# A change to a kernel

A Trainium2 kernel in Tile for eight cores. Each change is traced through the code before it is run; then its result is given, and at the end why.

## The inputs

From the reference program:

~~~python
kernel_name = 'mk_decoder_preln_d1_seqx_r8_6ad89b'
~~~

The reference program's inputs, by name, type and shape, before any split over the cores:

~~~text
x: bfloat16 [16, 128, 256]
ctx_2048: bfloat16 [16, 128, 256]
L0_attn_q_a_w: bfloat16 [256, 192]
L0_attn_q_a_ln_w: bfloat16 [192]
L0_attn_q_b_w: bfloat16 [192, 6144]
L0_attn_kv_a_w: bfloat16 [256, 128]
L0_attn_kv_a_ln_w: bfloat16 [64]
L0_attn_kv_b_w: bfloat16 [64, 8192]
L0_attn_o_w: bfloat16 [4096, 256]
L0_xattn_time_decay: bfloat16 [256]
L0_xattn_time_first: bfloat16 [256]
L0_ffn_Wr: bfloat16 [256, 8]
L0_ffn_Wg: bfloat16 [8, 256, 176]
L0_ffn_Wu: bfloat16 [8, 256, 176]
L0_ffn_Wd: bfloat16 [8, 176, 256]
L0_ffn_Sg: bfloat16 [256, 704]
L0_ffn_Su: bfloat16 [256, 704]
L0_ffn_Sd: bfloat16 [704, 256]
L0_ffn_Wsg: bfloat16 [256, 1]
~~~

## The kernel

This version passes the check below.

~~~python
import numpy as np
import ml_dtypes
from concourse import mybir
import concourse.bass as bass
F32 = mybir.dt.float32
BF16 = mybir.dt.bfloat16
ACT = mybir.ActivationFunctionType
ALU = mybir.AluOpType
AX = mybir.AxisListType
GROUPS = [list(range(8))]
NEG = -1.0e30
A8 = ("core_a", "core_b", "hbm")
def input_shard_spec():
    return {
        "x": (A8, None, None),
        "ctx_2048": (A8, None, None),
        "L0_attn_q_b_w": (None, A8),
        "L0_attn_kv_b_w": (None, A8),
        "L0_attn_o_w": (A8, None),
    }
def _tables():
    t = np.arange(128, dtype=np.float64)
    inv = 1.0 / 10000.0 ** (np.arange(0, 64, 2, dtype=np.float64) / 64)
    ang = t[:, None] * inv[None, :]
    cos, sin = np.cos(ang), np.sin(ang)
    f32 = np.concatenate([np.eye(128), cos, cos, -sin, sin], axis=1).astype(np.float32)
    bf = np.concatenate([np.eye(128), np.tile(cos.T, (4, 1)), np.tile(sin.T, (4, 1))], axis=1)
    sel = np.zeros((9, 17 * 128))
    for f in range(1408):
        sel[f // 176, f] = 0.5
    sel[8, 1408:2112] = 0.5
    return f32, bf.astype(ml_dtypes.bfloat16), sel.astype(ml_dtypes.bfloat16)
def kernel(tc, ins, outs):
    nc = tc.nc
    out = outs[0]
    g = lambda n: ins["L0_" + n][tuple(slice(None) for _ in ins["L0_" + n].shape)]
    tabf_np, tabb_np, sel_np = _tables()
    tabf_d = nc.inline_tensor(tabf_np, name="tabf")
    tabb_d = nc.inline_tensor(tabb_np, name="tabb")
    sel_d = nc.inline_tensor(sel_np, name="seltab")
    with (
        tc.sbuf_pool(name="w", bufs=1) as W,
        tc.sbuf_pool(name="s1", bufs=1) as S1,
        tc.sbuf_pool(name="s2", bufs=2) as S2,
        tc.sbuf_pool(name="s3", bufs=3) as S3,
        tc.sbuf_pool(name="s4", bufs=4) as S4,
        tc.psum_pool(name="psc", bufs=4) as PSC,
        tc.psum_pool(name="ppt", bufs=1) as PPT,
        tc.psum_pool(name="ppo", bufs=1) as PPO,
        tc.psum_pool(name="pmm", bufs=2) as PMM,
    ):
        def mmt(shape, dt=F32):
            return PMM.tile(shape, dt, tag="mm", name="mm")
        def sct(shape, dt=F32):
            return PSC.tile(shape, dt, tag="sc", name="sc")
        allR = W.tile([128, 8, 2, 4, 64], BF16, name="allR")
        allL = W.tile([128, 8, 2, 4, 64], BF16, name="allL")
        allV = W.tile([128, 8, 2, 256], BF16, name="allV")
        qaT = W.tile([128, 2, 2, 128], BF16, name="qaT")
        nc.vector.memset(allR[96:128], 0.0)
        nc.gpsimd.memset(allL[96:128, 0:4], 0.0)
        nc.vector.memset(allL[96:128, 4:8], 0.0)
        nc.vector.memset(qaT[96:128], 0.0)
        mhalf = W.tile([128, 4], F32, name="mhalf")
        nc.gpsimd.memset(mhalf[:], -0.5)
        one4 = W.tile([128, 4], F32, name="one4")
        nc.gpsimd.memset(one4[:], 1.0)
        warm_ = W.tile([128, 4], F32, name="warmpow")
        nc.gpsimd.tensor_tensor(out=warm_[:], in0=one4[:], in1=mhalf[:], op=ALU.pow)
        with tc.block(schedule_with_timeline_sim=True):
            qb = W.tile([96, 2, 768], BF16, name="qb")
            kvb = W.tile([64, 4, 256], BF16, name="kvb")
            ow = W.tile([128, 4, 256], BF16, name="ow")
            tabb = W.tile([128, 384], BF16, name="tabb")
            tabf = W.tile([128, 256], F32, name="tabf")
            xs = W.tile([128, 2, 256], BF16, name="xs")
            wa = W.tile([128, 2, 320], BF16, name="wa")
            nc.sync.dma_start(out=xs[:], in_=ins["x"][:, :, :].rearrange("b t c -> t b c"))
            nc.scalar.dma_start(out=tabb[:], in_=tabb_d[:, :])
            nc.sync.dma_start(out=qb[:], in_=g("attn_q_b_w").rearrange("(k p) n -> p k n", p=96))
            nc.scalar.dma_start(out=kvb[:], in_=g("attn_kv_b_w").rearrange("r (h n) -> r h n", h=4))
            nc.sync.dma_start(out=wa[:, :, 0:192], in_=g("attn_q_a_w").rearrange("(p k) n -> p k n", k=2))
            nc.scalar.dma_start(out=wa[:, :, 192:320], in_=g("attn_kv_a_w").rearrange("(p k) n -> p k n", k=2))
            nc.scalar.dma_start(out=ow[:], in_=g("attn_o_w").rearrange("(h p) n -> p h n", p=128))
            nc.sync.dma_start(out=tabf[:], in_=tabf_d[:, :])
            qln = W.tile([96, 2], BF16, name="qln")
            nc.sync.dma_start(out=qln[:], in_=g("attn_q_a_ln_w").rearrange("(k p) -> p k", p=96), allow_slow_non_contiguous=True)
            kln = W.tile([128, 64], BF16, name="kln")
            nc.scalar.dma_start(out=kln[:], in_=g("attn_kv_a_ln_w").unsqueeze(0).to_broadcast([128, 64]))
            cx = W.tile([128, 2, 256], BF16, name="cx")
            nc.sync.dma_start(out=cx[:], in_=ins["ctx_2048"][:, :, :].rearrange("b t c -> t b c"))
            tdb = W.tile([128, 2, 2], BF16, name="tdb")
            nc.scalar.dma_start(out=tdb[:, 0, :], in_=g("xattn_time_decay").rearrange("(p k) -> p k", k=2))
            nc.scalar.dma_start(out=tdb[:, 1, :], in_=g("xattn_time_first").rearrange("(p k) -> p k", k=2))
            wr = W.tile([128, 2, 9], BF16, name="wr")
            nc.sync.dma_start(out=wr[:, :, 0:8], in_=g("ffn_Wr").rearrange("(p k) n -> p k n", k=2), allow_slow_non_contiguous=True)
            nc.sync.dma_start(out=wr[:, :, 8:9], in_=g("ffn_Wsg").rearrange("(p k) n -> p k n", k=2), allow_slow_non_contiguous=True)
            sel = W.tile([128, 17, 128], BF16, name="sel")
            wg = W.tile([128, 2, 2176], BF16, name="wg")
            wu = W.tile([128, 2, 2176], BF16, name="wu")
            wd = W.tile([128, 17, 256], BF16, name="wd")
            def load_ffn(after):
                ds = []
                for (dst, rt, sh) in ((wg, "ffn_Wg", "ffn_Sg"), (wu, "ffn_Wu", "ffn_Su")):
                    for k in range(2):
                        ds.append(nc.sync.dma_start(
                            out=dst[:, k, 0:1408].rearrange("p (e f) -> p e f", e=8),
                            in_=g(rt).rearrange("e (p k) f -> k p e f", k=2)[k],
                        ))
                    ds.append(nc.sync.dma_start(out=dst[:, :, 1408:2112], in_=g(sh).rearrange("(p k) f -> p k f", k=2)))
                ds.append(nc.sync.dma_start(out=wd[:, 0:11, :], in_=g("ffn_Wd").rearrange("e f n -> (e f) n").rearrange("(j p) n -> p j n", p=128)))
                ds.append(nc.sync.dma_start(out=wd[:, 11:16, :], in_=g("ffn_Sd")[0:640, :].rearrange("(j p) n -> p j n", p=128)))
                ds.append(nc.sync.dma_start(out=wd[0:64, 16, :], in_=g("ffn_Sd")[640:704, :]))
                for d in ds:
                    tc.add_manual_dep(d.ins, after.ins.name, mybir.DependencyInfo(mybir.DependencyClass.Sync, mybir.DependencyReason.DATA), reason="weights after the exchange")
            identb = tabb[:, 0:128]
            cosT = tabb[:, 128:256]
            sinT = tabb[:, 256:384]
            identf = tabf[:, 0:128]
            cosK = tabf[:, 128:192]
            sinK = tabf[:, 192:256]
            def after(inst, dep):
                tc.add_manual_dep(inst.ins, dep.ins.name, mybir.DependencyInfo(mybir.DependencyClass.NoSync, mybir.DependencyReason.DATA), reason="order")
            def rsq(dst, src, eps, n, nm):
                tmp = S1.tile([128, 4], F32, name="rsqtmp" + nm)
                nc.gpsimd.tensor_scalar(out=tmp[:, 0:n], in0=src, scalar1=eps, scalar2=None, op0=ALU.add)
                return nc.gpsimd.tensor_tensor(out=dst, in0=tmp[:, 0:n], in1=mhalf[:, 0:n], op=ALU.pow)
            def layernorm(src, dst, nm):
                st = S1.tile([128, 6], F32, name="st_" + nm)
                nc.vector.bn_stats(out=st[:], in_=src)
                mv = S1.tile([128, 2], F32, name="mv_" + nm)
                nc.vector.bn_aggr(out=mv[:], in_=st[:])
                rs = S1.tile([128, 1], F32, name="rs_" + nm)
                rsq(rs[:], mv[:, 1:2], 1e-5, 1, nm)
                nmr = S1.tile([128, 1], F32, name="nmr_" + nm)
                nc.gpsimd.tensor_scalar(out=nmr[:], in0=mv[:, 0:1], scalar1=rs[:], scalar2=-1.0, op0=ALU.mult, op1=ALU.mult)
                nc.scalar.activation(dst, src, ACT.Identity, scale=rs[:], bias=nmr[:])
            def warm(src, n):
                pw_ = PPO.tile([128, 256], F32, tag="po", name="po")
                for _ in range(n):
                    nc.tensor.matmul(pw_[:], lhsT=identb, rhs=src, start=True, stop=True)
            CK = W.tile([128, 2, 65], BF16, name="CK")
            KT = W.tile([128, 2, 3, 128], BF16, name="KT")
            vT = W.tile([128, 2, 2, 128], F32, name="vT")
            qlnf = W.tile([96, 2], F32, name="qlnf")
            kd = W.tile([128, 2, 3, 2, 64], BF16, name="kdA")
            sc = W.tile([128, 2, 2], F32, name="sclA")
            ss = W.tile([128, 2, 2], F32, name="ssA")
            pqs = [None, None]
            def norm_x(b):
                st = W.tile([128, 6], F32, name="stA%d" % b)
                mv = W.tile([128, 2], F32, name="mvA%d" % b)
                rs = W.tile([128, 1], F32, name="rsA%d" % b)
                nc.vector.bn_stats(out=st[:], in_=xs[:, b, :])
                nc.vector.bn_aggr(out=mv[:], in_=st[:])
                rsq(rs[:], mv[:, 1:2], 1e-5, 1, "A%d" % b)
                xn = W.tile([128, 256], BF16, name="xnA%d" % b)
                nc.vector.tensor_scalar(out=xn[:], in0=xs[:, b, :], scalar1=mv[:, 0:1], scalar2=rs[:], op0=ALU.subtract, op1=ALU.mult)
                return xn
            def make_q(b, xn):
                pt = sct([128, 2, 128], BF16)
                for k in range(2):
                    nc.tensor.transpose(pt[:, k, :], xn[:, k::2], identb)
                xnT = W.tile([128, 2, 128], BF16, name="xnT%d" % b)
                nc.vector.tensor_copy(xnT[:], pt[:])
                pq = sct([128, 320])
                pqs[b] = pq
                for k in range(2):
                    nc.tensor.matmul(pq[:], lhsT=xnT[:, k, :], rhs=wa[:, k, :], start=(k == 0), stop=(k == 1))
                junk = S2.tile([128, 192], BF16, name="junk")
                nc.scalar.activation(junk[:], pq[:, 0:192], ACT.Square, scale=192.0 ** -0.5, accum_out=ss[:, b, 0:1])
                rsq(sc[:, b, 0:1], ss[:, b, 0:1], 1e-6, 1, "B%d" % b)
                junk = S2.tile([128, 192], BF16, name="junk")
                nc.scalar.activation(junk[:, 0:64], pq[:, 192:256], ACT.Square, scale=0.125, accum_out=ss[:, b, 1:2])
                if b == 0:
                    nc.vector.tensor_scalar(out=qlnf[:], in0=qln[:], scalar1=192.0 ** -0.5, scalar2=None, op0=ALU.mult)
                qa = W.tile([128, 192], BF16, name="qaA%d" % b)
                nc.scalar.activation(qa[:], pq[:, 0:192], ACT.Copy, scale=sc[:, b, 0:1])
                ptq = sct([96, 2, 128], BF16)
                for k in range(2):
                    nc.tensor.transpose(ptq[:, k, :], qa[:, 96 * k:96 * k + 96], identb)
                nc.scalar.activation(qaT[0:96, 0, b, :], ptq[:, 0, :], ACT.Copy, scale=qlnf[:, 0:1])
                return nc.vector.tensor_scalar(out=qaT[0:96, 1, b, :], in0=ptq[:, 1, :], scalar1=qlnf[:, 1:2], scalar2=None, op0=ALU.mult), xnT
            def make_k(b):
                pq = pqs[b]
                rsq(sc[:, b, 1:2], ss[:, b, 1:2], 1e-6, 1, "C%d" % b)
                r1 = S2.tile([128, 64], F32, name="r1")
                r2 = S2.tile([128, 64], F32, name="r2")
                nc.vector.tensor_tensor(out=r1[:], in0=pq[:, 256:320], in1=cosK, op=ALU.mult)
                nc.vector.tensor_tensor(out=r2[:, 0:32], in0=pq[:, 288:320], in1=sinK[:, 0:32], op=ALU.mult)
                nc.vector.tensor_tensor(out=r2[:, 32:64], in0=pq[:, 256:288], in1=sinK[:, 32:64], op=ALU.mult)
                nc.vector.tensor_tensor(out=kd[:, b, 1, 0, :], in0=r1[:], in1=r2[:], op=ALU.add)
                nc.vector.tensor_copy(kd[:, b, 2, 0, 0:32], kd[:, b, 1, 0, 32:64])
                nc.vector.tensor_scalar(out=kd[:, b, 2, 0, 32:64], in0=kd[:, b, 1, 0, 0:32], scalar1=-1.0, scalar2=None, op0=ALU.mult)
                nc.vector.scalar_tensor_tensor(out=kd[:, b, 0, 0, :], in0=pq[:, 192:256], scalar=sc[:, b, 1:2], in1=kln[:], op0=ALU.mult, op1=ALU.mult)
                nc.vector.tensor_copy(kd[:, b, :, 1, :], kd[:, b, :, 0, :])
                cp = nc.gpsimd.tensor_copy(CK[:, b, 0:64], kd[:, b, 0, 0, :])
                pt = PPT.tile([128, 3, 128], BF16, tag="pt", name="pt")
                for j in range(3):
                    nc.tensor.transpose(pt[:, j, :], kd[:, b, j, :, :].rearrange("p a d -> p (a d)"), identb)
                return nc.vector.tensor_copy(KT[:, b, :, :], pt[:]), cp
            xn0 = norm_x(0)
            mineR = W.tile([96, 2, 4, 64], BF16, name="mineR")
            mineL = W.tile([96, 2, 4, 64], BF16, name="mineL")
            mineV = W.tile([128, 2, 256], BF16, name="mineV")
            qT = W.tile([128, 4, 2, 96], BF16, name="qT")
            kvT = W.tile([128, 2, 4, 64], BF16, name="kvT")
            qb4 = qb[:].rearrange("p k (h n) -> p k h n", h=4)
            nc.vector.tensor_copy(mineR[:], qb4[:, :, :, 128:192])
            _, xnT0 = make_q(0, xn0)
            ps = sct([128, 4, 2, 96], BF16)
            for h in range(4):
                for k in range(2):
                    nc.tensor.transpose(ps[:, h, k, :], qb[:, k, h * 192:h * 192 + 128], identb[0:96, 0:96])
            nc.vector.tensor_copy(qT[:], ps[:])
            ps = sct([128, 2, 4, 64], BF16)
            for h in range(4):
                for v in range(2):
                    nc.tensor.transpose(ps[:, v, h, :], kvb[:, h, v * 128:v * 128 + 128], identb[0:64, 0:64])
            nc.vector.tensor_copy(kvT[:], ps[:])
            pw = mmt([96, 2, 4, 64])
            for h in range(4):
                for k in range(2):
                    nc.tensor.matmul(pw[:, k, h, :], lhsT=qT[:, h, k, :], rhs=kvT[:, 0, h, :], start=True, stop=True)
            nc.vector.tensor_copy(mineL[:], pw[:])
            pv = mmt([128, 2, 256])
            for h in range(4):
                r0 = 64 * (h % 2)
                nc.tensor.matmul(pv[r0:r0 + 64, h // 2, :], lhsT=kvT[:, 1, h, :], rhs=ow[:, h, :], start=True, stop=True)
            nc.scalar.copy(mineV[:], pv[:])
            fl = lambda t, p: t.rearrange(p)
            with tc.collective(replica_groups=GROUPS, shared_outs=[allR[:], allL[:], allV[:]], sems=3) as cc:
                sems = cc.sems
                incs = []
                for (dst, src, p, sem) in ((allR[0:96], mineR, "k h n", sems[0]), (allL[0:96], mineL, "k h n", sems[1]), (allV[:], mineV, "k n", sems[2])):
                    incs.append(cc.remote_dma_broadcast_einops(
                        dst.rearrange("p r %s -> p r (%s)" % (p, p)), src[:].rearrange("p %s -> p (%s)" % (p, p)),
                        remote_sem=sem, repeat="R p f -> S p R f"))
                for (dst, sem, inc) in zip((allR, allL, allV), sems, incs):
                    cc.wait_inc(sem, inc, acquire=[dst[:]])
            xn1 = norm_x(1)
            Qlat = W.tile([128, 2, 16, 128], BF16, name="Qlat")
            Qc = W.tile([128, 2, 16, 128], BF16, name="Qc")
            Qs = W.tile([128, 2, 16, 128], BF16, name="Qs")
            RC = W.tile([128, 2, 32], F32, name="RC")
            def proj(dst, src, b, gi):
                for i in range(4):
                    R, hp = 2 * gi + i // 2, i % 2
                    for k in range(2):
                        nc.tensor.matmul(
                            dst[:, i, :], lhsT=src[:, R, k, 2 * hp:2 * hp + 2, :].rearrange("p h n -> p (h n)"), rhs=qaT[:, k, b, :],
                            start=(k == 0), stop=(k == 1))
            def prj(b, gi):
                pX = sct([128, 4, 128])
                proj(pX, allR, b, gi)
                if gi % 2 or b:
                    src = S2.tile([128, 4, 128], BF16, name="X")
                    nc.scalar.copy(src[:], pX[:])
                else:
                    src = pX
                for (dst, tab) in ((Qc, cosT), (Qs, sinT)):
                    nc.vector.tensor_tensor(
                        out=dst[:, b, 4 * gi:4 * gi + 4, :], in0=src[:], in1=tab.unsqueeze(1).to_broadcast([128, 4, 128]), op=ALU.mult)
                pL = mmt([128, 4, 128])
                proj(pL, allL, b, gi)
                nc.scalar.copy(Qlat[:, b, 4 * gi:4 * gi + 4, :], pL[:])
            oT = W.tile([128, 2, 16, 128], BF16, name="oT")
            PTs, ons = {}, {}
            def scores(b, gi):
                sps = [sct([128, 4, 128]) for _ in range(2)]
                for j, Qx in enumerate((Qlat, Qc, Qs)):
                    for par in range(2):
                        r0 = 64 * par
                        nc.tensor.matmul(sps[par][:], lhsT=KT[r0:r0 + 64, b, j, :], rhs=Qx[r0:r0 + 64, b, 4 * gi:4 * gi + 4, :],
                                         start=(j == 0), stop=(j == 2))
                for par in range(2):
                    PT = S4.tile([128, 4, 128], BF16, name="PT")
                    nc.scalar.activation(PT[:], sps[par][:], ACT.Exp)
                    nc.gpsimd.affine_select(out=PT[:], in_=PT[:], pattern=[[0, 4], [1, 128]], base=0, channel_multiplier=-1, compare_op=ALU.is_ge, fill=0.0)
                    PTs[b, gi, par] = PT
            def pv_(b, gi):
                on = S3.tile([128, 4, 2, 64], BF16, name="on")
                ons[b, gi] = on
                for par in range(2):
                    PT = PTs[b, gi, par]
                    po = mmt([128, 4, 65])
                    for i in range(4):
                        nc.tensor.matmul(po[:, i, :], lhsT=PT[:, i, :], rhs=CK[:, b, :], start=True, stop=True)
                    rc = RC[:, b, gi * 8 + par * 4:gi * 8 + par * 4 + 4]
                    nc.vector.reciprocal(rc, po[:, :, 64])
                    nc.vector.tensor_tensor(out=on[:, :, par, :], in0=po[:, :, 0:64], in1=rc.unsqueeze(2).to_broadcast([128, 4, 64]), op=ALU.mult)
            def otr(b, gi):
                on = ons[b, gi]
                pt = PPT.tile([128, 4, 128], BF16, tag="pt", name="pt")
                for i in range(4):
                    nc.tensor.transpose(pt[:, i, :], on[:, i, :, :].rearrange("p a d -> p (a d)"), identb)
                if b == 0:
                    nc.vector.tensor_copy(oT[:, b, 4 * gi:4 * gi + 4, :], pt[:])
                else:
                    nc.scalar.copy(oT[:, b, 4 * gi:4 * gi + 4, :], pt[:])
            warm(xnT0[:].rearrange("p k t -> p (k t)"), 10)
            prj(0, 0)
            anchor_k, anchor_p = make_k(0)
            prj(0, 1)
            last, _ = make_q(1, xn1)
            load_ffn(last)
            anchor_k, anchor_p = make_k(1)
            nc.gpsimd.memset(CK[:, :, 64:65], 1.0)
            pt = sct([128, 2, 2, 128], BF16)
            for b in range(2):
                for k in range(2):
                    nc.tensor.transpose(pt[:, b, k, :], cx[:, b, k::2], identb)
            nc.scalar.copy(vT[:], pt[:])
            after(nc.gpsimd.memset(sel[:], 0.0), anchor_p)
            nc.scalar.dma_start(out=sel[0:9], in_=sel_d[:, :].rearrange("e (j f) -> e j f", j=17))
            after(nc.gpsimd.memset(wg[:, :, 2112:2176], 0.0), anchor_p)
            after(nc.gpsimd.memset(wu[:, :, 2112:2176], 0.0), anchor_p)
            after(nc.gpsimd.memset(wd[64:128, 16, :], 0.0), anchor_p)
            tdf = W.tile([128, 2, 2], F32, name="tdf")
            after(nc.vector.tensor_copy(tdf[:], tdb[:]), anchor_k)
            wrf = W.tile([128, 2, 9], F32, name="wrf")
            after(nc.vector.tensor_copy(wrf[:], wr[:]), anchor_k)
            wdec = W.tile([128, 2], F32, name="wdec")
            nc.scalar.activation(wdec[:], tdf[:, 0, :], ACT.Exp)
            nc.vector.tensor_scalar(out=wdec[:], in0=wdec[:], scalar1=-1.0, scalar2=None, op0=ALU.mult)
            xn2T = W.tile([128, 2, 2, 128], BF16, name="xn2T")
            x2 = W.tile([128, 2, 256], F32, name="x2")
            CT = W.tile([128, 2, 128], BF16, name="CT")
            C9s = [W.tile([128, 128], BF16, name="C9_%d" % b) for b in range(2)]
            for b in range(2):
                after(nc.gpsimd.memset(C9s[b][:], 0.0), anchor_p)
            def post(b):
                def bnk(shape, dt=F32):
                    if b == 0:
                        return PPO.tile(shape, dt, tag="po", name="po")
                    return PPT.tile(shape, dt, tag="pt", name="pt")
                pp = bnk([128, 256])
                for pr in range(16):
                    nc.tensor.matmul(pp[:], lhsT=oT[:, b, pr, :], rhs=allV[:, pr // 2, pr % 2, :], start=(pr == 0), stop=(pr == 15))
                x1 = S1.tile([128, 256], F32, name="x1_%d" % b)
                nc.vector.tensor_tensor(out=x1[:], in0=pp[:], in1=xs[:, b, :], op=ALU.add)
                kn = S1.tile([128, 256], F32, name="kn_%d" % b)
                layernorm(x1[:], kn[:], "x%d" % b)
                yield
                pk = bnk([128, 2, 128])
                for k in range(2):
                    nc.tensor.transpose(pk[:, k, :], kn[:, k::2], identf)
                kT = S1.tile([128, 2, 128], F32, name="kT_%d" % b)
                nc.scalar.copy(kT[:], pk[:])
                kU = S1.tile([128, 2, 128], F32, name="kU_%d" % b)
                for k in range(2):
                    nc.scalar.activation(kU[:, k, :], pk[:, k, :], ACT.Identity, bias=tdf[:, 1, k:k + 1])
                PP = S1.tile([128, 2, 129], F32, name="PP_%d" % b)
                AA = S1.tile([128, 2, 129], F32, name="AA_%d" % b)
                BB = S1.tile([128, 2, 129], F32, name="BB_%d" % b)
                after(nc.gpsimd.memset(PP[:, :, 0:1], -1e38), anchor_p)
                after(nc.gpsimd.memset(AA[:, :, 0:1], 0.0), anchor_p)
                after(nc.gpsimd.memset(BB[:, :, 0:1], 0.0), anchor_p)
                for k in range(2):
                    nc.vector.tensor_tensor_scan(out=PP[:, k, 1:129], data0=wdec[:, k:k + 1].to_broadcast([128, 128]), data1=pk[:, k, :], initial=-1e38, op0=ALU.add, op1=ALU.max)
                D = S1.tile([128, 4, 2, 128], F32, name="D_%d" % b)
                Q = S1.tile([128, 2, 128], F32, name="Q_%d" % b)
                prev, cur = PP[:, :, 0:128], PP[:, :, 1:129]
                for k in range(2):
                    nc.vector.scalar_tensor_tensor(out=D[:, 0, k, :], in0=PP[:, k, 0:128], scalar=wdec[:, k:k + 1], in1=PP[:, k, 1:129], op0=ALU.add, op1=ALU.subtract)
                nc.gpsimd.tensor_tensor(out=D[:, 1], in0=kT[:], in1=cur, op=ALU.subtract)
                yield
                E = S1.tile([128, 4, 2, 128], F32, name="E_%d" % b)
                nc.scalar.activation(E[:, 0:2], D[:, 0:2], ACT.Exp)
                nc.gpsimd.tensor_tensor(out=Q[:], in0=prev, in1=kU[:], op=ALU.subtract)
                nc.scalar.activation(D[:, 2], Q[:], ACT.Relu, scale=-1.0)
                nc.scalar.activation(D[:, 3], Q[:], ACT.Relu)
                nc.scalar.activation(E[:, 2:4], D[:, 2:4], ACT.Exp, scale=-1.0)
                AV = S1.tile([128, 2, 128], F32, name="AV_%d" % b)
                nc.gpsimd.tensor_tensor(out=AV[:], in0=E[:, 1], in1=vT[:, b], op=ALU.mult)
                n1 = D[:, 0]
                n2 = D[:, 1]
                d1 = D[:, 2]
                for k in range(2):
                    nc.vector.tensor_tensor_scan(out=BB[:, k, 1:129], data0=E[:, 0, k, :], data1=E[:, 1, k, :], initial=0.0, op0=ALU.mult, op1=ALU.add)
                nc.gpsimd.tensor_tensor(out=n2, in0=E[:, 3], in1=vT[:, b], op=ALU.mult)
                nc.vector.tensor_tensor(out=d1, in0=E[:, 2], in1=BB[:, :, 0:128], op=ALU.mult)
                nc.vector.tensor_tensor(out=d1, in0=d1, in1=E[:, 3], op=ALU.add)
                for k in range(2):
                    nc.vector.tensor_tensor_scan(out=AA[:, k, 1:129], data0=E[:, 0, k, :], data1=AV[:, k, :], initial=0.0, op0=ALU.mult, op1=ALU.add)
                nc.gpsimd.tensor_tensor(out=n1, in0=E[:, 2], in1=AA[:, :, 0:128], op=ALU.mult)
                nc.gpsimd.tensor_tensor(out=n1, in0=n1, in1=n2, op=ALU.add)
                y = D[:, 3]
                for k in range(2):
                    nc.vector.reciprocal(d1[:, k], d1[:, k])
                nc.vector.tensor_tensor(out=y, in0=n1, in1=d1, op=ALU.mult)
                yield
                py = bnk([128, 128, 2])
                for k in range(2):
                    nc.tensor.transpose(py[:, :, k], y[:, k, :], identf)
                nc.vector.tensor_tensor(out=x2[:, b, :], in0=py.rearrange("p c k -> p (c k)"), in1=x1[:], op=ALU.add)
                xn2 = S1.tile([128, 256], F32, name="xn2_%d" % b)
                layernorm(x2[:, b, :], xn2, "f%d" % b)
                pt = bnk([128, 2, 128])
                for k in range(2):
                    nc.tensor.transpose(pt[:, k, :], xn2[:, k::2], identf)
                xf = S1.tile([128, 2, 128], F32, name="xf_%d" % b)
                nc.scalar.copy(xf[:], pt[:])
                nc.gpsimd.tensor_copy(xn2T[:, :, b, :], xf[:])
                pr_ = bnk([128, 9])
                for k in range(2):
                    nc.tensor.matmul(pr_[:], lhsT=xf[:, k, :], rhs=wrf[:, k, :], start=(k == 0), stop=(k == 1))
                lg = pr_
                m8 = S1.tile([128, 8], F32, name="m8_%d" % b)
                nc.vector.max(out=m8[:], in_=lg[:, 0:8])
                C9 = C9s[b]
                nmx = S1.tile([128, 1], F32, name="nmx_%d" % b)
                nc.vector.tensor_scalar(out=nmx[:], in0=m8[:, 0:1], scalar1=-1.0, scalar2=None, op0=ALU.mult)
                ex = S1.tile([128, 8], F32, name="ex_%d" % b)
                sm = S1.tile([128, 2], F32, name="sm_%d" % b)
                nc.scalar.activation(ex[:], lg[:, 0:8], ACT.Exp, bias=nmx[:], accum_out=sm[:, 0:1])
                nc.scalar.activation(sm[:, 1:2], lg[:, 8:9], ACT.Tanh, scale=0.5)
                nc.gpsimd.tensor_scalar(out=C9[:, 8:9], in0=sm[:, 1:2], scalar1=0.5, scalar2=0.5, op0=ALU.mult, op1=ALU.add)
                msk = S1.tile([128, 8], F32, name="msk_%d" % b)
                nc.vector.tensor_scalar(out=msk[:], in0=lg[:, 0:8], scalar1=m8[:, 1:2], scalar2=None, op0=ALU.is_ge)
                rcp = S1.tile([128, 1], F32, name="rcp_%d" % b)
                nc.vector.reciprocal(rcp[:], sm[:, 0:1])
                nc.vector.scalar_tensor_tensor(out=C9[:, 0:8], in0=ex[:], scalar=rcp[:], in1=msk[:], op0=ALU.mult, op1=ALU.mult)
                pt = bnk([128, 128], BF16)
                nc.tensor.transpose(pt[:], C9[:], identb)
                nc.scalar.copy(CT[:, b, :], pt[:])
                yield
            def exact_attention(b):
                mask = S1.tile([128, 4, 2, 128], F32, name="D_%d" % b)[:, 0, 0, :]
                nc.gpsimd.memset(mask, 0.0)
                nc.gpsimd.affine_select(out=mask, in_=mask, pattern=[[-1, 128]], base=0, channel_multiplier=1, compare_op=ALU.is_ge, fill=NEG)
                def bank():
                    if b == 0:
                        return PPO.tile([128, 4, 128], BF16, tag="po", name="po")
                    return PPT.tile([128, 4, 128], BF16, tag="pt", name="pt")
                with tc.For_i(0, 16, 4) as g4:
                    on = S3.tile([128, 4, 2, 64], BF16, name="on")
                    Qg = [S3.tile([128, 4, 128], BF16, name=n) for n in ("th", "gs", "cm")]
                    for (q, Qx) in zip(Qg, (Qlat, Qc, Qs)):
                        nc.vector.tensor_copy(q[:], Qx[:, b, bass.ds(g4, 4), :])
                    for par in range(2):
                        r0 = 64 * par
                        sq = sct([128, 4, 128])
                        for i in range(4):
                            for j in range(3):
                                nc.tensor.matmul(sq[:, i, :], lhsT=Qg[j][r0:r0 + 64, i, :],
                                                 rhs=KT[r0:r0 + 64, b, j, :], start=(j == 0), stop=(j == 2))
                        sm = S1.tile([128, 4, 2, 128], F32, name="E_%d" % b).rearrange("p a c t -> p (a c t)")[:, 0:512].rearrange("p (a t) -> p a t", a=4)
                        nc.vector.tensor_tensor(out=sm, in0=sq[:], in1=mask.unsqueeze(1).to_broadcast([128, 4, 128]), op=ALU.add)
                        mx = S1.tile([128, 4], F32, name="mx")
                        nc.vector.reduce_max(out=mx[:], in_=sm, axis=AX.X)
                        nc.vector.tensor_scalar(out=mx[:], in0=mx[:], scalar1=-1.0, scalar2=None, op0=ALU.mult)
                        P = S2.tile([128, 4, 128], BF16, name="X")
                        for i in range(4):
                            nc.scalar.activation(P[:, i, :], sm[:, i, :], ACT.Exp, bias=mx[:, i:i + 1])
                        pt = bank()
                        for i in range(4):
                            nc.tensor.transpose(pt[:, i, :], P[:, i, :], identb)
                        PT = S4.tile([128, 4, 128], BF16, name="PT")
                        nc.vector.tensor_copy(PT[:], pt[:])
                        po = mmt([128, 4, 65])
                        for i in range(4):
                            nc.tensor.matmul(po[:, i, :], lhsT=PT[:, i, :], rhs=CK[:, b, :], start=True, stop=True)
                        rc = S1.tile([128, 4], F32, name="mx")
                        nc.vector.reciprocal(rc[:], po[:, :, 64])
                        nc.vector.tensor_tensor(out=on[:, :, par, :], in0=po[:, :, 0:64], in1=rc[:].unsqueeze(2).to_broadcast([128, 4, 64]), op=ALU.mult)
                    pt = bank()
                    for i in range(4):
                        nc.tensor.transpose(pt[:, i, :], on[:, i, :, :].rearrange("p a d -> p (a d)"), identb)
                    nc.vector.tensor_copy(oT[:, b, bass.ds(g4, 4), :], pt[:])
            badi = W.tile([1, 2], mybir.dt.int32, name="badi")
            def sums_unsafe(b):
                fc = S1.tile([128, 32], F32, name="fc_%d" % b)
                fl = S1.tile([128, 1], F32, name="fl_%d" % b)
                nc.vector.tensor_scalar(out=fc[:], in0=RC[:, b, :], scalar1=1e-20, scalar2=1e20, op0=ALU.max, op1=ALU.min)
                nc.vector.tensor_tensor(out=fc[:], in0=fc[:], in1=RC[:, b, :], op=ALU.not_equal)
                nc.vector.reduce_max(out=fl[:], in_=fc[:], axis=AX.X)
                pf = mmt([1, 1])
                nc.tensor.matmul(pf[:], lhsT=fl[:], rhs=one4[:, 0:1], start=True, stop=True)
                nc.vector.tensor_copy(badi[0:1, b:b + 1], pf[:])
            def redo_if(b):
                bad = nc.values_load(badi[0:1, b:b + 1], min_val=0, max_val=128)
                with tc.If(bad > 0):
                    exact_attention(b)
                    for _ in post(b):
                        pass
                    ffn(b, loop=True)
            hT = W.tile([128, 17, 2, 128], BF16, name="hT")
            fin = W.tile([128, 2, 256], BF16, name="fin")
            allO = [W.tile([128, 8, 256], BF16, name="allO%d" % b) for b in range(2)]
            def ffn(b, loop=False):
                pd = mmt([128, 256])
                def cols(t, a, n):
                    return t[:, bass.ds(a, n)] if loop else t[:, a:a + n]
                def tiles(t, a, n):
                    return t[:, bass.ds(a, n), b, :] if loop else t[:, a:a + n, b, :]
                def up(j0, m):
                    pg, pu, pc = sct([128, 4, 128]), sct([128, 4, 128]), mmt([128, 4, 128])
                    for (dst, w_) in ((pg, wg), (pu, wu)):
                        for i in range(m):
                            j = j0 + i
                            for k in range(2):
                                nc.tensor.matmul(dst[:, i, :], lhsT=cols(w_[:, k, :], 128 * j, 128), rhs=xn2T[:, k, b, :], start=(k == 0), stop=(k == 1))
                    for i in range(m):
                        nc.tensor.matmul(pc[:, i, :], lhsT=cols(sel[:].rearrange("p j f -> p (j f)"), 128 * (j0 + i), 128), rhs=CT[:, b, :], start=True, stop=True)
                    th = S3.tile([128, 4, 128], BF16, name="th")
                    nc.scalar.activation(th[:, 0:m], pg[:, 0:m], ACT.Tanh, scale=0.5)
                    gs = S3.tile([128, 4, 128], BF16, name="gs")
                    nc.scalar.copy(gs[:, 0:m], pg[:, 0:m])
                    cm = S3.tile([128, 4, 128], BF16, name="cm")
                    nc.scalar.copy(cm[:, 0:m], pc[:, 0:m])
                    gu = S3.tile([128, 4, 128], BF16, name="gu")
                    nc.vector.scalar_tensor_tensor(out=gu[:, 0:m], in0=th[:, 0:m], scalar=1.0, in1=pu[:, 0:m], op0=ALU.add, op1=ALU.mult)
                    gc = S3.tile([128, 4, 128], BF16, name="gc")
                    if b == 0:
                        nc.gpsimd.tensor_tensor(out=gc[:, 0:m], in0=gs[:, 0:m], in1=cm[:, 0:m], op=ALU.mult)
                        nc.vector.tensor_tensor(out=tiles(hT, j0, m), in0=gu[:, 0:m], in1=gc[:, 0:m], op=ALU.mult)
                    else:
                        nc.vector.tensor_tensor(out=gc[:, 0:m], in0=gs[:, 0:m], in1=gu[:, 0:m], op=ALU.mult)
                        nc.vector.tensor_tensor(out=tiles(hT, j0, m), in0=gc[:, 0:m], in1=cm[:, 0:m], op=ALU.mult)
                def down(j0):
                    for j in range(j0, min(j0 + 4, 17)):
                        nc.tensor.matmul(pd[:], lhsT=hT[:, j, b, :], rhs=wd[:, j, :], start=(j == 0), stop=(j == 16))
                if loop:
                    with tc.For_i(0, 16, 4) as j0:
                        up(j0, 4)
                    up(16, 1)
                    for j0 in range(0, 17, 4):
                        down(j0)
                else:
                    up(0, 4)
                    for j0 in range(4, 17, 4):
                        up(j0, min(4, 17 - j0))
                        down(j0 - 4)
                    down(16)
                nc.vector.tensor_tensor(out=fin[:, b, :], in0=pd[:], in1=x2[:, b, :], op=ALU.add)
            def send(b):
                with tc.collective(replica_groups=GROUPS, shared_outs=[allO[b][:]], sems=1) as cc:
                    (so,) = cc.sems
                    io = cc.remote_dma_broadcast_einops(allO[b][:], fin[:, b, :], remote_sem=so, repeat="R p f -> S p R f")
                    cc.wait_inc(so, io, acquire=[allO[b][:]])
                nc.sync.dma_start(out=out[:, :, :].rearrange("(r b) t c -> b t r c", r=8)[b], in_=allO[b][:])
            def att(b, s):
                if s < 4:
                    scores(b, s)
                if s < 2:
                    prj(b, s + 2)
                if 0 <= s - 1 < 4:
                    pv_(b, s - 1)
                if 0 <= s - 2:
                    otr(b, s - 2)
            p0, p1 = post(0), post(1)
            for s in range(6):
                att(0, s)
            next(p0)
            prj(1, 0)
            prj(1, 1)
            att(1, 0)
            att(1, 1)
            att(1, 2)
            att(1, 3)
            att(1, 4)
            att(1, 5)
            next(p0)
            next(p0)
            next(p0)
            next(p1)
            next(p1)
            next(p1)
            next(p1)
            ffn(0)
            sums_unsafe(0)
            sums_unsafe(1)
            redo_if(0)
            send(0)
            ffn(1)
            redo_if(1)
            send(1)
~~~

## The check

Each version is built for the chip and then run in the instruction-level simulator with its race detector on. The run must end, and the outputs must be finite and agree with the reference within bounds. A version can fail by a data race, a semaphore race, a deadlock, NaN or inf, wrong values, a read of memory that it has not written, or a refusal by the build. The simulator fills memory that was never written with NaN and refuses most reads of bytes that still belong to an earlier tile. Tile gives a tile its slot at its first write; tiles of one tag take their slots in the order in which the code first writes them, while other ready work may be reordered; a deadlock over slots is found when the kernel is built. The race detector takes semaphore waits and drains, with what follows from them, as order. Queue order serves between TensorE's matmuls and transposes, except in the row-tile case below; on another engine it does not order a compute instruction's write after an earlier compute instruction's read, whatever the distance. It also counts as data races, when nothing orders them, two engines on one PSUM bank and 32-partition quadrant, reads included; two matmuls from different row tiles of one tiling mode into one bank and quadrant; and two Pool instructions in which different Q7 cores both read or both write the same 16 partitions, the cores being counted from each operand's start partition. A wait on an engine's compute instruction covers its earlier compute instructions. Most reads of SBUF or PSUM bytes last written under another tensor's name are refused, padding included.

## Change 1, to the kernel above

~~~diff
--- before.py
+++ after.py
@@ -207,7 +207,6 @@
             kvT = W.tile([128, 2, 4, 64], BF16, name="kvT")
             qb4 = qb[:].rearrange("p k (h n) -> p k h n", h=4)
             nc.vector.tensor_copy(mineR[:], qb4[:, :, :, 128:192])
-            _, xnT0 = make_q(0, xn0)
             ps = sct([128, 4, 2, 96], BF16)
             for h in range(4):
                 for k in range(2):
@@ -238,6 +237,7 @@
                         remote_sem=sem, repeat="R p f -> S p R f"))
                 for (dst, sem, inc) in zip((allR, allL, allV), sems, incs):
                     cc.wait_inc(sem, inc, acquire=[dst[:]])
+            _, xnT0 = make_q(0, xn0)
             xn1 = norm_x(1)
             Qlat = W.tile([128, 2, 16, 128], BF16, name="Qlat")
             Qc = W.tile([128, 2, 16, 128], BF16, name="Qc")
@@ -302,33 +302,9 @@
             prj(0, 0)
             anchor_k, anchor_p = make_k(0)
             prj(0, 1)
-            last, _ = make_q(1, xn1)
-            load_ffn(last)
-            anchor_k, anchor_p = make_k(1)
-            nc.gpsimd.memset(CK[:, :, 64:65], 1.0)
-            pt = sct([128, 2, 2, 128], BF16)
-            for b in range(2):
-                for k in range(2):
-                    nc.tensor.transpose(pt[:, b, k, :], cx[:, b, k::2], identb)
-            nc.scalar.copy(vT[:], pt[:])
-            after(nc.gpsimd.memset(sel[:], 0.0), anchor_p)
-            nc.scalar.dma_start(out=sel[0:9], in_=sel_d[:, :].rearrange("e (j f) -> e j f", j=17))
-            after(nc.gpsimd.memset(wg[:, :, 2112:2176], 0.0), anchor_p)
-            after(nc.gpsimd.memset(wu[:, :, 2112:2176], 0.0), anchor_p)
-            after(nc.gpsimd.memset(wd[64:128, 16, :], 0.0), anchor_p)
-            tdf = W.tile([128, 2, 2], F32, name="tdf")
-            after(nc.vector.tensor_copy(tdf[:], tdb[:]), anchor_k)
-            wrf = W.tile([128, 2, 9], F32, name="wrf")
-            after(nc.vector.tensor_copy(wrf[:], wr[:]), anchor_k)
-            wdec = W.tile([128, 2], F32, name="wdec")
-            nc.scalar.activation(wdec[:], tdf[:, 0, :], ACT.Exp)
-            nc.vector.tensor_scalar(out=wdec[:], in0=wdec[:], scalar1=-1.0, scalar2=None, op0=ALU.mult)
             xn2T = W.tile([128, 2, 2, 128], BF16, name="xn2T")
             x2 = W.tile([128, 2, 256], F32, name="x2")
             CT = W.tile([128, 2, 128], BF16, name="CT")
-            C9s = [W.tile([128, 128], BF16, name="C9_%d" % b) for b in range(2)]
-            for b in range(2):
-                after(nc.gpsimd.memset(C9s[b][:], 0.0), anchor_p)
             def post(b):
                 def bnk(shape, dt=F32):
                     if b == 0:
@@ -550,7 +526,33 @@
                 if 0 <= s - 2:
                     otr(b, s - 2)
             p0, p1 = post(0), post(1)
-            for s in range(6):
+            for s in range(2):
+                att(0, s)
+            last, _ = make_q(1, xn1)
+            load_ffn(last)
+            anchor_k, anchor_p = make_k(1)
+            nc.gpsimd.memset(CK[:, :, 64:65], 1.0)
+            pt = sct([128, 2, 2, 128], BF16)
+            for b in range(2):
+                for k in range(2):
+                    nc.tensor.transpose(pt[:, b, k, :], cx[:, b, k::2], identb)
+            nc.scalar.copy(vT[:], pt[:])
+            after(nc.gpsimd.memset(sel[:], 0.0), anchor_p)
+            nc.scalar.dma_start(out=sel[0:9], in_=sel_d[:, :].rearrange("e (j f) -> e j f", j=17))
+            after(nc.gpsimd.memset(wg[:, :, 2112:2176], 0.0), anchor_p)
+            after(nc.gpsimd.memset(wu[:, :, 2112:2176], 0.0), anchor_p)
+            after(nc.gpsimd.memset(wd[64:128, 16, :], 0.0), anchor_p)
+            tdf = W.tile([128, 2, 2], F32, name="tdf")
+            after(nc.vector.tensor_copy(tdf[:], tdb[:]), anchor_k)
+            wrf = W.tile([128, 2, 9], F32, name="wrf")
+            after(nc.vector.tensor_copy(wrf[:], wr[:]), anchor_k)
+            wdec = W.tile([128, 2], F32, name="wdec")
+            nc.scalar.activation(wdec[:], tdf[:, 0, :], ACT.Exp)
+            nc.vector.tensor_scalar(out=wdec[:], in0=wdec[:], scalar1=-1.0, scalar2=None, op0=ALU.mult)
+            C9s = [W.tile([128, 128], BF16, name="C9_%d" % b) for b in range(2)]
+            for b in range(2):
+                after(nc.gpsimd.memset(C9s[b][:], 0.0), anchor_p)
+            for s in range(2, 6):
                 att(0, s)
             next(p0)
             prj(1, 0)
~~~

### Trace

1. The hunks, in order:
   - Hunk 1 removes `_, xnT0 = make_q(0, xn0)` from before the weight transposes. It touches tag `sc`, `qaT`, `ss`, `sc` and `qlnf`.
   - Hunk 2 puts that call back after the collective, before `xn1 = norm_x(1)`.
   - Hunk 3 removes a block after `prj(0, 1)`: `make_q(1, xn1)`, `load_ffn`, `make_k(1)`, the memset of `CK[:, :, 64:65]`, the `vT` transposes, the zeroing of `sel`/`wg`/`wu`/`wd`, `tdf`, `wrf`, `wdec` and `C9s`.
   - Hunk 4 runs `att(0, 0)` and `att(0, 1)`, then the moved block, then `for s in range(2, 6)`.

2. Hunks 1 and 2: does anything between the two places need `make_q(0)`? The stretch computes `qT`, `kvT`, `mineL` and `mineV` from `qb`, `kvb` and `ow`, and sends `mineR`, `mineL` and `mineV`. None of these reads `qaT`, `xnT0` or `pqs`. The first readers are `warm(xnT0...)` and `proj`, both later. `qlnf` is written inside the b == 0 call before its own use. Closed.

3. Slots of tag `sc` (four): the order is now ps, ps, then pt, pq0, ptq of `make_q(0)`, then pX of `prj(0, 0)`. The long-lived one is pq0, last read in `make_k(0)`.
   - At pX of `prj(0, 0)` only pq0 must stay held. `prj(0, 1)` follows `make_k(0)`.
   - `att(0, 0)` takes two score tiles and a pX; `att(0, 1)` does the same. Each is freed by an Exp, a copy or a multiply that needs no later slot.
   - `make_q(1)` takes pt, pq1 and ptq. `make_k(1)` frees pq1, and then the `vT` tile is taken.
   
   No cycle of slots arises.

4. Tag `pt` (one slot): `make_k(0)` takes it, then `make_k(1)`, then `otr(0, 0)` at s = 2. Each is evacuated before the next needs it. The eight banks (4 + 1 + 1 + 2) are unchanged. Closed.

5. Names bound late: `post` uses `tdf`, `wdec`, `C9s`, `wrf` and `anchor_p`. `p0, p1 = post(0), post(1)` only makes the generators, and the first body runs at `next(p0)`, after `range(2, 6)`. By then the moved block has bound every one of these names. Closed by the position of `next(p0)`.

6. Does any part of `att(0, 0)` or `att(0, 1)` read what the moved block writes?
   - At s = 0, `scores(0, 0)` runs because 0 < 4, and so does `prj(0, 2)`. `0 <= s - 1` is false.
   - `scores(0, 0)` reads `KT[r0:r0 + 64, 0, j, :]`, written by `make_k(0)`, and `Qlat/Qc/Qs[..., 0, 0:4, :]`, written by `prj(0, 0)`. This part is in order.

7. At s = 1, `scores(0, 1)` reads groups 4:8, written by `prj(0, 1)`. `prj(0, 3)` reads `qaT[:, :, 0]`. Then `0 <= 0 < 4` holds, so `pv_(0, 0)` runs, with `rhs=CK[:, b, :]`, which is `CK[:, 0, 0:65]`.
   - Who has written those 65 columns? Columns 0 to 63 come from `nc.gpsimd.tensor_copy(CK[:, b, 0:64], kd[:, b, 0, 0, :])` in `make_k(0)`.
   - Column 64 comes only from `nc.gpsimd.memset(CK[:, :, 64:65], 1.0)`, which now stands after `att(0, 1)`.

8. Could the scheduler bring that memset forward? Dependencies are recorded in the order in which the code traces the accesses. The matmul read of column 64 is traced first, so the later memset is a write after a read and has to wait for it. Reordering cannot turn it into the producer. No other line writes column 64. `CK` is a single tile under its own name in a `bufs=1` pool, so nothing earlier filled that column for it.

9. Effect: in `pv_(0, 0)` eight matmuls (two parities, four i) read an unwritten column. It is filled with NaN, and it feeds `po[:, i, 64]`, the softmax denominator. From there `nc.vector.reciprocal(rc, po[:, :, 64])` feeds `RC` and, through the multiply, `on`. `pv_(0, 1)` at s = 2 follows the memset and is sound. The run-time redo through `exact_attention` comes far too late to undo the read.

10. Remaining moved pieces: `load_ffn(last)` still precedes `ffn(0)`. `sel`, `wg`, `wu` and `wd` padding are zeroed before `ffn(0)`, and `vT` before `post`. `make_k(1)` still precedes `att(1, 0)`. `after(..., anchor_p)` names the `make_k(1)` copy as before. No operand changed engine or memory. These close.

11. Weighing: the one fault is certain on every schedule, because traced order puts the read of `CK[:, 0, 64]` before its only write. It is met first as a read of memory never written. The forecast is a failure for the unwritten read; the nearest alternative is the same fault reported as NaN.

Verdict before the run: it reads memory that it has not written, or goes out of bounds (chance of passing: 3 in 100).

### Result

The version read memory that it had not written, or went out of bounds.

~~~text
concourse.bass_interp.WorkerFailure: Worker process crashed during simulation: 1 (exit code 1), 2 (exit code 1), 3 (exit code 1), 4 (exit code 1), 5 (exit code 1), 6 (exit code 1), 7 (exit code 1), 8 (exit code 1)
Worker 1 raised RuntimeError: Attempt to read data for sbuf tensor CK_167 (id: 29) accessed memory that's partially uninitialized
(The other workers' errors are in this exception's `raised`, and on stderr.)
~~~

## Trying a fix

Step 7 of the trace found this fault. The message's `CK_167` is `CK`; its "partially uninitialized" part is column 64 of `CK[:, b, :]` in `pv_(0, 0)`. The repair must trace the ones memset before `att(0, 1)` and can leave the rest of the moved block alone.

~~~diff
--- before.py
+++ after.py
@@ -527,4 +527,5 @@
                     otr(b, s - 2)
             p0, p1 = post(0), post(1)
+            nc.gpsimd.memset(CK[:, :, 64:65], 1.0)
             for s in range(2):
                 att(0, s)
@@ -532,5 +533,4 @@
             load_ffn(last)
             anchor_k, anchor_p = make_k(1)
-            nc.gpsimd.memset(CK[:, :, 64:65], 1.0)
             pt = sct([128, 2, 2, 128], BF16)
             for b in range(2):
~~~

The memset now precedes `pv_(0, 0)` in traced order, so the matmuls wait for it and all 65 columns are written. `make_k(1)` later writes only `CK[:, 1, 0:64]`, which leaves both ones columns intact. No tile or slot is added. The remaining risk is a fault that the early crash hid; the trace finds none, so a pass is likely. Chance of passing: 92 in 100.

The patched version passed the check.

The pass confirms that the ones column now has its writer before `pv_(0, 0)`, and that the crash hid no fault that the check finds in the patched version; it was not run on a chip. The patch cures the fault and keeps the reordering except for the place of this memset. Directly after the `CK` tile is made would also serve.

## Why change 1 failed

The deciding rule comes from the code's order and the check: a read traced ahead of the only write of its bytes cannot be served by that write, which becomes a write after a read. Before the change, the memset stood ahead of the first `att` call and so protected the column.

A chip could be harmed too (not run): the column would hold whatever SBUF held, and the sums of the exponentials weighted by it are inverted and scale the output of heads in batch 0, group 0. The redo would replace that output only if `sums_unsafe(0)` flags some reciprocal of batch 0; a wrong one between 1e-20 and 1e20 passes its test.

The trace in hindsight. Step 7 decided it, and step 8 closed the escape through reordering. Both hold, and the failing run and the pass of the patched version agree with them.

The patched version keeps the rest of the reordering, so its pass supports the closures of steps 2 to 5 and 10 on slots and late-bound names. The check named no second fault.

To carry over. When a block of setup is moved past calls that consume its tiles, list for each tile every column range the first consumer reads and find its writer ahead of that read; a constant column set apart from the main copy is easily left behind.
